# A change to a kernel

A Trainium2 kernel in raw Bass. Each change is traced through the code before it is run; then its result is given, and at the end why.

## The inputs

The reference program's inputs, by name, type and shape:

~~~text
x: float32 [16, 256, 512]
ctx_2048: float32 [16, 256, 512]
L0_attn_wq: float32 [512, 2048]
L0_attn_wk: float32 [512, 2048]
L0_attn_wv: float32 [512, 2048]
L0_attn_wo: float32 [2048, 512]
L0_xattn_gamma: float32 []
L0_ffn_router_w: float32 [512, 16]
L0_ffn_router_b: float32 [16]
L0_ffn_expert_w: float32 [512, 512]
L0_ffn_expert_b: float32 [512]
~~~

## The kernel

This version passes the check below. Parts that the changes do not touch are left out, as marked.

~~~python
import concourse.bass as bass
from concourse import mybir
from contextlib import ExitStack
import numpy as np
F32 = mybir.dt.float32
F32R = mybir.dt.float32r
BF16 = mybir.dt.bfloat16
I32 = mybir.dt.int32
ALU = mybir.AluOpType
ACT = mybir.ActivationFunctionType
AX = mybir.AxisListType
P = 128
B, L, D = 16, 256, 512
TILES = B * L // P
TB = L // P
CB = D // P
H, HD = 16, 128
HG = 4
# ... lines 19 to 21 left out
KBLK = 3
XH, XD = 8, 32
XPT = P // XD
E = 16
# ... lines 26 to 30 left out
CH_Q, CH_K, CH_V, CH_O = 0, CB, 2 * CB, 3 * CB
# ... lines 32 to 35 left out
def rstd_of_all(nc, act, dve, rstd, tmp, s_in, s_sqrt, s_step, turn=0, scale=1.0):
# ... lines 37 to 51 left out
def layer_norm_1(nc, x, w_all, xt, cst, wts):
    ident = cst["ident"]
# ... lines 54 to 56 left out
    with ctx:
        def sb(name, shape, dt):
            return ctx.enter_context(nc.sbuf_tensor(name, shape, dt))
        def sem(name):
            return ctx.enter_context(nc.semaphore(name))
        QUARTERS = 4
        per = TILES // QUARTERS
        pairs = B // 2
        x_all = sb("x_all", [P, TILES, D], F32)
        bn = sb("bn1", [P, TILES, 6], F32)
        mv = sb("mv1", [P, TILES, 2], F32)
        tmp = sb("rs_tmp1", [P, 2, TILES], F32)
        rstd = sb("rstd1", [P, TILES], F32)
        xn = sb("xn1", [P, 2, D], F32)
        parts = [sb(f"parts{i}", [P, 2, CB, L], F32R) for i in range(2)]
        ps = [ctx.enter_context(nc.psum_tensor(f"n1ps{i}", [P, CB, P], F32)) for i in range(2)]
        s_x = [sem(f"n1_x{i}") for i in range(QUARTERS)]
        s_const = sem("n1_const")
        s_bn, s_mv, s_var = sem("n1_bn"), sem("n1_mv"), sem("n1_var")
# ... lines 76 to 132 left out
            def normed(n):
                if n >= 2:
                    dve.wait_ge(s_tr, n - 1)
                nc.vector.tensor_scalar(xn[:, n % 2, :], x_all[:, n, :], mv[:, n, 0:1], rstd[:, n:n + 1],
                                        ALU.subtract, ALU.mult).then_inc(s_xn, 1)
# ... lines 138 to 191 left out
def self_attention(nc, x, w_all, rope, xt, x1, mv2, cst, wts):
    ident, identb, mask = cst["ident"], cst["identb"], cst["mask"]
    ctx = ExitStack()
    with ctx:
        def sb(name, shape, dt):
            return ctx.enter_context(nc.sbuf_tensor(name, shape, dt))
        def pb(name):
            return ctx.enter_context(nc.psum_tensor(name, [P, 512], F32))
        def sem(name):
            return ctx.enter_context(nc.semaphore(name))
# ... lines 202 to 210 left out
        prt = sb("prt", [P, 4, KBLK * P], F32)
# ... lines 212 to 215 left out
        nmx = sb("nmx", [P, 4, TB], F32)
        rsum = sb("rsum", [P, 4, TB], F32)
        rinv = sb("rinv", [P, 4, TB], F32)
        bn = sb("bn2", [P, 4, 6], F32)
        PJ = [pb(f"pj{i}") for i in range(3)]
        SC = [pb(f"sc{i}") for i in range(2)]
        TR = pb("tr")
        OB = [pb(f"ob{i}") for i in range(2)]
# ... lines 224 to 226 left out
        s_xi, s_xo = sem("a_xi"), sem("a_xo")
# ... lines 228 to 230 left out
        s_sc, s_nmx, s_exp = sem("a_sc"), sem("a_nmx"), sem("a_exp")
        s_ri, s_pr = sem("a_ri"), sem("a_pr")
        s_pt, s_pte, s_pv = sem("a_pt"), sem("a_pte"), sem("a_pv")
        s_ohi, s_olo = sem("a_ohi"), sem("a_olo")
        s_x1 = sem("a_x1")
        s_bn = sem("a_bn")
        block = ctx.enter_context(nc.Block())
        xv = x.rearrange("b (t p) d -> b p t d", p=P)
        PAIRS = B // 2
        UNITS = G * PAIRS
        STEPS = UNITS * 2 * HG
        SLOTS = 16
        FRAME = [("V", 0, 0), ("V", 0, 1), ("V", 0, 2), ("V", 0, 3), ("Q", 0, 2), ("K", 0, 2), ("O", -1, 0), ("O", -1, 1),
                 ("Q", 0, 3), ("K", 0, 3), ("O", -1, 2), ("O", -1, 3), ("Q", 1, 0), ("K", 1, 0), ("Q", 1, 1), ("K", 1, 1)]
        FIRST, LAST = -4, SLOTS * UNITS + 12
        at, number, place, count = {}, {}, {}, {"QK": 0, "V": 0, "O": 0}
        for s in range(FIRST, LAST):
            kind, ahead, i = FRAME[s % SLOTS]
# ... lines 249 to 284 left out
        def _(sp):
# ... lines 286 to 288 left out
            def load_raw(g, kind, c):
# ... lines 290 to 292 left out
                src = w_all[g, {"Q": CH_Q, "K": CH_K, "V": CH_V, "O": CH_O}[kind] + c]
                sp.dma_start(raw[:, i % 4, :], src).then_inc(s_raw[i % 4], 16)
            def load_xio(u):
                src = xv if u < PAIRS else x1
# ... lines 297 to 342 left out
        def _(pe):
# ... lines 344 to 353 left out
            def projection(kind, u, i):
                n, g = number[kind, u, i], u // PAIRS
                bank, xn = PJ[n % 3], xnt[u % 2]
# ... lines 357 to 360 left out
                for c in range(CB):
                    w = chunk_of(g, kind, c)
                    for xpart, wpart in ((0, whi), (0, wlo), (1, whi)):
                        moving = xn[:, xpart, c, :, :].rearrange("p b n -> p (b n)")
                        if kind == "V":
                            last = nc.tensor.matmul(bank[:, :], moving[:, i * P:(i + 1) * P], wpart[:, w, :],
                                                    start=(k == 0), stop=(k == 3 * CB - 1))
                        else:
                            last = nc.tensor.matmul(bank[:, :], wpart[:, w, i * HD:(i + 1) * HD], moving,
# ... lines 370 to 372 left out
            def out_projection(u, i):
# ... lines 374 to 378 left out
                for h in range(HG):
                    for k, (o, w) in enumerate(((ohi, whi), (ohi, wlo), (olo, whi))):
                        last = nc.tensor.matmul(PJ[n % 3][:, :], o[:, h, tok], w[:, CH_O + h, :],
                                                start=(h == 0 and k == 0), stop=(h == HG - 1 and k == 2))
                last.then_inc(s_blk, 1)
            def scores(a):
                u, h, b = a // 8, a % 8 // 2, a % 2
                pe.wait_ge(s_rot, place["K", u, h] + 1)
                if a >= 2:
                    pe.wait_ge(s_exp, 2 * a - 2)
                bank, qT, kT = SC[a % 2], qk[0][h][:, b, :], qk[1][h][:, b, :]
                nc.tensor.matmul(bank[:, 0:P], qT[:, 0:P], kT[:, 0:P], start=True, stop=False)
                nc.tensor.matmul(bank[:, 0:P], identb[:, :], mask[:, :], start=False, stop=True)
                nc.tensor.matmul(bank[:, P:3 * P], qT[:, P:2 * P], kT[:, 0:2 * P], start=True, stop=False)
                nc.tensor.matmul(bank[:, 2 * P:3 * P], identb[:, :], mask[:, :], start=False,
                                 stop=True).then_inc(s_sc, 1)
            def prob_transposes(a):
# ... lines 396 to 398 left out
                for k in range(KBLK):
                    last = nc.tensor.transpose(TR[:, k * P:(k + 1) * P], pr[:, a % 4, k * P:(k + 1) * P], ident[:, :])
                last.then_inc(s_pt, 1)
            def weigh(a):
                u, h, b = a // 8, a % 8 // 2, a % 2
                pe.wait_ge(s_pte, a + 1)
                pe.wait_ge(s_vev, place["V", u, 2 * b + 1] + 1)
                if b == 0 and a >= 4:
                    pe.wait_ge(s_olo, a // 2 - 1)
                bank, o = OB[h % 2], b * L
                hd, v = slice(h * HD, (h + 1) * HD), v_sb[u % 2]
                nc.tensor.matmul(bank[:, o:o + L], v[:, 2 * b, hd], prt[:, a % 4, 0:2 * P], start=True, stop=False)
                nc.tensor.matmul(bank[:, o + P:o + L], v[:, 2 * b + 1, hd], prt[:, a % 4, 2 * P:3 * P],
                                 start=False, stop=True).then_inc(s_pv, 1)
# ... lines 413 to 428 left out
        def _(act):
            def v_evac(u, i):
                act.wait_ge(s_blk, number["V", u, i] + 1)
                if u >= 2:
                    act.wait_ge(s_pv, 8 * (u - 1))
                nc.scalar.activation(v_sb[u % 2][:, i, :], PJ[number["V", u, i] % 3][:, :], ACT.Copy).then_inc(s_vev, 1)
            def exps(a):
                act.wait_ge(s_nmx, 2 * a + 2)
                if a >= 4:
                    act.wait_ge(s_pt, a - 3)
                for t in range(TB):
                    lo, hi = (0, P) if t == 0 else (P, 3 * P)
                    nc.scalar.activation(pr[:, a % 4, lo:hi], SC[a % 2][:, lo:hi], ACT.Exp, bias=nmx[:, a % 4, t:t + 1],
                                         accum_out=rsum[:, a % 4, t:t + 1]).then_inc(s_exp, 1)
            def pt_evac(a):
                act.wait_ge(s_pt, a + 1)
                if a >= 4:
                    act.wait_ge(s_pv, a - 3)
                nc.scalar.activation(prt[:, a % 4, :], TR[:, 0:KBLK * P], ACT.Copy).then_inc(s_pte, 1)
            def o_round(u, h):
                act.wait_ge(s_pv, 8 * u + 2 * h + 2)
                if u:
                    act.wait_ge(s_blk, number["O", u - 1, 3] + 1)
                nc.scalar.activation(ohi[:, h, :], OB[h % 2][:, :], ACT.Copy).then_inc(s_ohi, 1)
            def w_round(g, kind, c):
# ... lines 454 to 456 left out
                nc.scalar.activation(whi[:, chunk_of(g, kind, c), :], raw[:, i % 4, :], ACT.Copy).then_inc(s_whi, 1)
            for s in range(0, LAST + 1):
                if s - 1 in at and at[s - 1][0] == "V":
                    v_evac(*at[s - 1][1:])
                for ahead, h in ROUND_AT.get(s % SLOTS, ()):
                    if 0 <= s // SLOTS + ahead < UNITS:
                        o_round(s // SLOTS + ahead, h)
                if s % 2 and 0 <= (s - 3) // 2 < STEPS:
                    pt_evac((s - 3) // 2)
                if s % 2 == 0 and 0 <= s // 2 < STEPS:
                    exps(s // 2)
                for part in converted(s):
                    w_round(*part)
        @block.vector
        def _(dve):
            half = HD // 2
            def rope_mul(kind, u, h):
# ... lines 474 to 480 left out
                def table(rows, k):
                    return trig[rows, k, :].unsqueeze(1).broadcast_to([rows.stop - rows.start, 2, L])
                top, low = slice(0, half), slice(half, HD)
                nc.vector.tensor_tensor(ro, bank, table(slice(0, P), q), ALU.mult)
                nc.vector.tensor_tensor(sw[top], bank[low], table(low, q + 1), ALU.mult)
                nc.vector.tensor_tensor(sw[low], bank[top], table(top, q + 1), ALU.mult).then_inc(s_mul, 1)
            def residual(u, i):
                dve.wait_ge(s_xi, 32 * (u + 1))
                n = number["O", u, i]
                dve.wait_ge(s_blk, n + 1)
                row = xio[:, i // 2, i % 2, :]
                nc.vector.tensor_tensor(row, PJ[n % 3][:, :], row, ALU.add).then_inc(s_x1, 1)
                if u >= UNITS - PAIRS:
                    k = 4 * (u - (UNITS - PAIRS)) + i
                    dve.wait_ge(s_x1, 4 * u + i + 1)
                    nc.vector.bn_stats(bn[:, i, :], row).then_inc(s_bn, 1)
                    dve.wait_ge(s_bn, 2 * k + 1)
                    nc.vector.bn_aggr(mv2[:, k, :], bn[:, i, :]).then_inc(s_bn, 1)
            def maxima(a):
                dve.wait_ge(s_sc, a + 1)
                for t in range(TB):
                    lo, hi = (0, P) if t == 0 else (P, 3 * P)
                    nc.vector.tensor_reduce(nmx[:, a % 4, t:t + 1], SC[a % 2][:, lo:hi], AX.X, ALU.max,
                                            negate=True).then_inc(s_nmx, 1)
            def normalise(a):
                dve.wait_ge(s_exp, 2 * a + 2)
                nc.vector.reciprocal(rinv[:, a % 4, :], rsum[:, a % 4, :]).then_inc(s_ri, 1)
                dve.wait_ge(s_ri, a + 1)
                for t in range(TB):
                    lo, hi = (0, P) if t == 0 else (P, 3 * P)
                    nc.vector.tensor_scalar(pr[:, a % 4, lo:hi], pr[:, a % 4, lo:hi], rinv[:, a % 4, t:t + 1], None,
                                            ALU.mult).then_inc(s_pr, 1)
            def o_rest(u, h):
                dve.wait_ge(s_ohi, HG * u + h + 1)
                nc.vector.tensor_tensor(olo[:, h, :], OB[h % 2][:, :], ohi[:, h, :].bitcast(F32),
                                        ALU.subtract).then_inc(s_olo, 1)
            dve.wait_ge(s_trig, 16)
            for s in range(FIRST, LAST + 1):
                if s - 1 in at:
                    kind, u, i = at[s - 1]
                    if kind in "QK":
                        rope_mul(kind, u, i)
                    elif kind == "O":
                        residual(u, i)
                for ahead, h in REST_AT.get(s % SLOTS, ()):
                    if 0 <= s // SLOTS + ahead < UNITS:
                        o_rest(s // SLOTS + ahead, h)
                if s % 2 == 0 and 0 <= s // 2 < STEPS:
                    maxima(s // 2)
                if s % 2 and 0 <= (s - 1) // 2 < STEPS:
                    normalise((s - 1) // 2)
            dve.wait_ge(s_bn, 2 * TILES)
def cross_attention(nc, x1, ctx_in, gamma, sq, sk, mv2, mv3, x2, cst):
    ident = cst["ident"]
    ctx = ExitStack()
    with ctx:
        def sb(name, shape, dt):
            return ctx.enter_context(nc.sbuf_tensor(name, shape, dt))
        def pb(name):
            return ctx.enter_context(nc.psum_tensor(name, [P, 512], F32))
        def sem(name):
# ... lines 542 to 911 stand in the diff
    with ctx:
        def sb(name, shape, dt):
            return ctx.enter_context(nc.sbuf_tensor(name, shape, dt))
        def pb(name):
            return ctx.enter_context(nc.psum_tensor(name, [P, 512], F32))
        def sem(name):
            return ctx.enter_context(nc.semaphore(name))
        TE = TILES * E
        BITS = 30
        PER = TE // 4
        z = sb("z", [P, TILES, D], F32)
        ew = sb("ew", [P, CB, D], F32)
        ewp = [sb(f"ewp{i}", [P, CB, D], F32R) for i in range(2)]
        rw = sb("rw", [P, CB, E], F32)
        rwp = [sb(f"rwp{i}", [P, CB, E], F32R) for i in range(2)]
        eb = sb("eb", [P, D], F32)
        rb = sb("rb", [P, E], F32)
        tmp = sb("rs_tmp3", [P, 2, TILES], F32)
        rstd = sb("rstd3", [P, TILES], F32)
        xn = sb("xn3", [P, 2, D], F32)
        xp = [sb(f"xp{i}", [P, 2, CB * P], F32R) for i in range(2)]
        prob = sb("prob", [P, TILES, E], F32)
        rmax = sb("rmax", [P, TILES], F32)
        rinv = sb("rinv3", [P, TILES], F32)
        bits = sb("bits", [P, 2, E], I32)
        thr = sb("thr", [P, E], I32)
        add = sb("add", [P, E], I32)
        cand = sb("cand", [P, E], I32)
        taken = sb("taken", [P, TILES, E], BF16)
        equal = sb("equal", [P, TILES, E], BF16)
        count = sb("count", [P, E], F32)
# ... lines 943 to 945 left out
        hold = sb("hold4", [P, 1], F32)
        held_out = sb("held_out", [P, 2], F32)
        TR = [pb(f"f_tr{i}") for i in range(2)]
        ZB = [pb(f"f_z{i}") for i in range(2)]
        LB = pb("f_l")
        CN = pb("f_cn")
        TB2 = pb("f_tb")
# ... lines 953 to 962 left out
        s_soft, s_exp = sem("f_soft"), sem("f_exp")
        s_cand, s_cnt, s_srch = sem("f_cand"), sem("f_cnt"), sem("f_srch")
        s_pick, s_rank = sem("f_pick"), sem("f_rank")
        s_out, s_st = sem("f_out"), sem("f_st")
        block = ctx.enter_context(nc.Block())
        ov = out.rearrange("b (t p) d -> b p t d", p=P)
        def col(ap, n):
            return ap[:, bass.ds(n, 1), :].rearrange("p o d -> p (o d)")
# ... lines 971 to 973 left out
        def _(sp):
            sp.dma_start(ew[:, :, :], expert_w.rearrange("(c p) n -> p c n", p=P)).then_inc(s_w, 16)
            sp.dma_start(rw[:, :, :], router_w.rearrange("(c p) n -> p c n", p=P)).then_inc(s_w, 16)
            sp.dma_start(eb[:, :], expert_b.rearrange("(a n) -> a n", a=1).broadcast_to([P, D])).then_inc(s_b, 16)
            sp.dma_start(rb[:, :], router_b.rearrange("(a n) -> a n", a=1).broadcast_to([P, E])).then_inc(s_b, 16)
            def turn(b):
                sp.wait_ge(s_out, 2 * b + 2)
                sp.dma_start(ov[bass.ds(b, 1)].rearrange("o p t d -> (o p) t d"),
                             z[:, bass.ds(2 * b, 2), :]).then_inc(s_st, 16)
            turns(sp, B, turn)
            sp.wait_ge(s_st, 16 * B)
        def lookahead(eng, first, step):
            for t in range(2):
                first(t)
            for t in range(2):
                step(t, t, True)
            with eng.Fori(1, TILES // 2 - 1) as i:
# ... lines 991 to 997 left out
        def _(pe):
            pe.wait_ge(s_wlo, 2)
            def product(out_bank, t, w):
                k = 0
                for c in range(CB):
                    for a, b in ((0, 0), (0, 1), (1, 0)):
                        last = nc.tensor.matmul(out_bank, xp[t][:, a, c * P:(c + 1) * P], w[b][:, c, :],
# ... lines 1005 to 1007 left out
            def transposes(n, t):
# ... lines 1009 to 1012 left out
                for c in range(CB):
                    last = nc.tensor.transpose(TR[t][:, c * P:(c + 1) * P], xn[:, t, c * P:(c + 1) * P], ident[:, :])
                last.then_inc(s_tr, 1)
            def logits(n, t, more2):
                pe.wait_ge(s_lo, n + 1)
                product(LB[:, bass.ds(n * E, E)], t, rwp).then_inc(s_lg, 1)
# ... lines 1019 to 1021 left out
            def count_taken():
                for i in range(4):
                    last = nc.tensor.matmul(CN[:, 0:PER], ones[:, :], flat(taken[:, i * (TILES // 4):(i + 1) * (TILES // 4), :]),
                                            start=(i == 0), stop=(i == 3))
                last.then_inc(s_cnt, 1)
# ... lines 1027 to 1042 left out
        def _(act):
# ... lines 1044 to 1047 left out
            def split(n, t, more2):
                act.wait_ge(s_tr, n + 1)
                if not (isinstance(n, int) and n < 2):
                    act.wait_ge(s_lg, n - 1)
                nc.scalar.activation(xp[t][:, 0, :], TR[t][:, :], ACT.Copy).then_inc(s_hi, 1)
                act.wait_ge(s_lo, n + 1)
                nc.scalar.activation(z[:, at(n), :].rearrange("p o d -> p (o d)"), TR[t][:, :],
                                     ACT.Copy).then_inc(s_keep, 1)
# ... lines 1056 to 1089 left out
        def _(dve):
# ... lines 1091 to 1099 left out
            def normed(n, t):
                if not (isinstance(n, int) and n < 2):
                    dve.wait_ge(s_tr, n - 1)
                nc.vector.tensor_scalar(xn[:, t, :], x2[:, at(n), :].rearrange("p o d -> p (o d)"), mv3[:, at(n), 0],
                                        rstd[:, at(n)], ALU.subtract, ALU.mult).then_inc(s_xn, 1)
# ... lines 1105 to 1132 left out
            STEPS = 5
# ... lines 1134 to 1166 left out
            while shift < TILES:
                src, dst = run[a], run[1 - a]
# ... lines 1169 to 1184 left out
def decoder_layer(nc, x, ctx_in, w_all, gamma, router_w, router_b, expert_w, expert_b, rope, out):
    xt = nc.dram_tensor("xt_scratch", [B, P, 2, CB, L], F32).ap()
    x1 = nc.dram_tensor("x1_scratch", [B, P, TB, D], F32).ap()
    sq = nc.dram_tensor("sq_scratch", [2, 2, P, D], F32).ap()
    sk = nc.dram_tensor("sk_scratch", [2, 2, P, D], F32).ap()
    ctx = ExitStack()
    with ctx:
        def sb(name, shape, dt):
            return ctx.enter_context(nc.sbuf_tensor(name, shape, dt))
        cst = dict(ident=sb("ident", [P, P], F32), identb=sb("identb", [P, P], BF16), mask=sb("mask", [P, P], BF16),
                   ones=sb("ones", [P, P], BF16), tri=sb("tri", [P, P], BF16))
        mv2 = sb("mv2", [P, TILES, 2], F32)
        mv3 = sb("mv3", [P, TILES, 2], F32)
# ... lines 1198 to 1200 left out
            def sem(name):
                return weights.enter_context(nc.semaphore(name))
# ... lines 1203 to 1207 left out
        x2 = sb("x2", [P, TILES, D], F32)
# ... lines 1209 to 1240 left out
~~~

## The check

Each version is built for the chip and then run in the instruction-level simulator with its race detector on. The run must end, and the outputs must be finite and agree with the reference within bounds. A version can fail by a data race, a semaphore race, a deadlock, NaN or inf, wrong values, a read of memory that it has not written, or a refusal by the build. The simulator fills memory that was never written with NaN and refuses most reads of bytes that still belong to an earlier tile.

## Change 1, to the kernel above

~~~diff
--- before.py
+++ after.py
@@ -542,370 +542,323 @@
             return ctx.enter_context(nc.semaphore(name))
         PARTS = 3
         KS = PARTS * XD
+        KM = KS + 2
+        AHEAD = 6
+        RING = 5
+        STACKS = 3
+        STEPS = CB * TILES
         gam = sb("gam", [P, 1], F32)
         tmp = sb("rs_tmp2", [P, 2, TILES], F32)
         rstd = sb("rstd2", [P, TILES], F32)
-        cin = sb("cin", [P, 2, D], F32)
+        cin = sb("cin", [P, 4, D], F32)
         xn = sb("xn2", [P, D], F32)
         qp = sb("qp", [P, 2, D], F32R)
         kp = sb("kp", [P, 2, D], F32R)
-        qst = [sb(f"qst{i}", [P, XPT, D], F32R) for i in range(2)]
-        kst = [sb(f"kst{i}", [P, XPT, D], F32R) for i in range(2)]
+        qst = [sb(f"qst{i}", [P, XPT, D], F32R) for i in range(STACKS)]
+        kst = [sb(f"kst{i}", [P, XPT, D], F32R) for i in range(STACKS)]
         vt = sb("vt", [P, 2, CB, P], F32)
-        prt = [sb(f"xprt{i}", [P, XPT, CB, D], F32) for i in range(2)]
-        nmx = sb("xnmx", [P, 2, CB], F32)
-        nmp = sb("xnmp", [P, 2, CB, XD], F32R)
+        prt = [sb(f"xprt{i}", [P, XPT, D], F32) for i in range(RING)]
+        nmx = sb("xnmx", [P, 2, XPT * CB], F32)
+        mhi = sb("xmhi", [XPT * CB, P], F32R)
+        mlo = sb("xmlo", [XPT * CB, P], F32R)
         ones = sb("xones", [P, XD], F32)
         rq = sb("xrq", [P, CB * XPT], F32)
         rrep = sb("xrrep", [P, CB, P], F32)
-        osb = sb("xosb", [P, D], F32)
+        osb = [sb(f"xosb{i}", [P, D], F32) for i in range(2)]
         ssb = sb("xssb", [P, D], F32)
         onm = sb("xonm", [P, D], F32)
         bn = sb("bn3", [P, 6], F32)
-        agg = sb("agg3", [P, 2], F32)
-        hold = sb("hold3", [P, 1], F32)
         SC = [pb(f"xsc{i}") for i in range(2)]
         ST = [pb(f"xst{i}") for i in range(2)]
-        MB = pb("xmb")
+        MX = pb("xmx")
         OB = pb("xob")
         SU = pb("xsu")
         VB = pb("xvb")
         s_gam, s_var, s_sqrt, s_step = sem("x_gam"), sem("x_var"), sem("x_sqrt"), sem("x_step")
-        s_xi = [sem(f"x_xi{i}") for i in range(2)]
-        s_ci = [sem(f"x_ci{i}") for i in range(2)]
+        s_xi = [sem(f"x_xi{i}") for i in range(4)]
+        s_ci = [sem(f"x_ci{i}") for i in range(4)]
         s_qn, s_qhi, s_qlo = sem("x_qn"), sem("x_qhi"), sem("x_qlo")
         s_khi, s_klo = sem("x_khi"), sem("x_klo")
         s_qw, s_kw = sem("x_qw"), sem("x_kw")
-        s_st = [[sem(f"x_st{i}{k}") for k in range(2)] for i in range(2)]
+        s_st = [sem(f"x_st{i}") for i in range(STACKS)]
+        s_row = [sem(f"x_row{i}") for i in range(STACKS)]
         s_ones = sem("x_ones")
+        s_sc, s_mx = sem("x_sc"), sem("x_mx")
+        s_mt, s_mhi, s_mlo = sem("x_mt"), sem("x_mhi"), sem("x_mlo")
         s_vt, s_vte = sem("x_vt"), sem("x_vte")
-        s_sc = sem("x_sc")
-        s_mx = sem("x_mx")
-        s_nm = sem("x_nm")
-        s_mr = sem("x_mr")
-        s_row = sem("x_row")
-        s_ts = sem("x_ts")
-        s_exp = sem("x_exp")
-        s_pv = sem("x_pv")
-        s_oe = sem("x_oe")
-        s_sq = sem("x_sq")
-        s_ri = sem("x_ri")
-        s_rr = sem("x_rr")
-        s_rt = sem("x_rt")
-        s_on = sem("x_on")
-        s_x2 = sem("x_x2")
-        s_bn, s_mv = sem("x_bn"), sem("x_mv")
+        s_ts, s_exp = sem("x_ts"), sem("x_exp")
+        s_pv, s_add, s_su = sem("x_pv"), sem("x_add"), sem("x_su")
+        s_oe, s_se = sem("x_oe"), sem("x_se")
+        s_sq, s_ri, s_rr, s_rt = sem("x_sq"), sem("x_ri"), sem("x_rr"), sem("x_rt")
+        s_on, s_x2, s_bn = sem("x_on"), sem("x_x2"), sem("x_bn")
         block = ctx.enter_context(nc.Block())
         cv = ctx_in.rearrange("b (t p) d -> (b t) p d", p=P)
         x1v = x1.rearrange("b p t d -> b t p d")
-        def col(ap, n):
-            return ap[:, n, :] if isinstance(n, int) else ap[:, bass.ds(n, 1), :].rearrange("p o d -> p (o d)")
-        def all_tiles(eng, item, unroll=4):
-            item(0, 0, True, True, True)
-            item(1, 1, False, True, True)
-            with eng.Fori(1, 1 + (TILES - 4) // unroll) as i:
-                for k in range(unroll):
-                    item(unroll * i + (2 - unroll + k), k % 2, False, True, True)
-            item(TILES - 2, 0, False, True, False)
-            item(TILES - 1, 1, False, False, False)
-        def ahead(n, h, d, more):
-            return (n, h + d, True) if h + d < XPT else (n + 1, h + d - XPT, more)
-        def stacks(n, t):
-            per = 32 * PARTS
-            return per * (n // 2 + 1) if isinstance(n, int) else (per // 2) * (n - t) + per
-        def loads(n, t):
-            return 16 * (n // 2 + 1) if isinstance(n, int) else 8 * (n - t) + 16
+        FIRST, LAST = -4 * CB, CB * (TILES + 2)
+        def tile(n):
+            return 0 <= n < TILES
         @block.sync
         def _(sp):
             sp.dma_start(gam[:, :], gamma.rearrange("(a b) -> a b", a=1).broadcast_to([P, 1])).then_inc(s_gam, 16)
-            def load(n, t, b=None):
-                dst = x2[:, n, :] if isinstance(n, int) else x2[:, bass.ds(n, 1), :].rearrange("p o d -> p (o d)")
-                if isinstance(n, int):
-                    src, csrc = x1v[n // 2, t], cv[n]
-                else:
-                    src = x1v[bass.ds(b, 1), t].rearrange("o p d -> (o p) d")
-                    csrc = cv[bass.ds(n, 1)].rearrange("o p d -> (o p) d")
-                sp.dma_start(dst, src).then_inc(s_xi[t], 16)
-                sp.dma_start(cin[:, t, :], csrc).then_inc(s_ci[t], 16)
-            def write_parts(count, t):
-                sp.dma_start(sq[t].rearrange("h p d -> p h d"), qp[:, :, :].bitcast(F32)).then_inc(s_qw, 16)
-                sp.wait_ge(s_klo, count)
-                sp.dma_start(sk[t].rearrange("h p d -> p h d"), kp[:, :, :].bitcast(F32)).then_inc(s_kw, 16)
-            def parts_written(n):
-                sp.wait_ge(s_qw, 16 * n + 16)
-                sp.wait_ge(s_kw, 16 * n + 16)
-            def read_stacks(t, k):
-                hs = slice(2 * k, 2 * k + 2)
-                qv = sq[t].rearrange("h (j r) d -> h r j d", j=XPT)
-                kv = sk[t].rearrange("h (j r) d -> h r j d", j=XPT)
+            def load(m):
+                if m >= 4:
+                    sp.wait_ge(s_vt, m - 3)
+                    sp.wait_ge(s_klo, m - 3)
+                sp.dma_start(x2[:, m, :], x1v[m // 2, m % 2]).then_inc(s_xi[m % 4], 16)
+                sp.dma_start(cin[:, m % 4, :], cv[m]).then_inc(s_ci[m % 4], 16)
+            def write_parts(m):
+                sp.wait_ge(s_qlo, m + 1)
+                sp.dma_start(sq[m % 2].rearrange("h p d -> p h d"), qp[:, :, :].bitcast(F32)).then_inc(s_qw, 16)
+                sp.wait_ge(s_klo, m + 1)
+                sp.dma_start(sk[m % 2].rearrange("h p d -> p h d"), kp[:, :, :].bitcast(F32)).then_inc(s_kw, 16)
+            def read_stacks(m):
+                sp.wait_ge(s_qw, 16 * m + 16)
+                sp.wait_ge(s_kw, 16 * m + 16)
+                if m >= STACKS:
+                    sp.wait_ge(s_ts, 16 * (m - STACKS) + 16)
+                qv = sq[m % 2].rearrange("h (j r) d -> h r j d", j=XPT)
+                kv = sk[m % 2].rearrange("h (j r) d -> h r j d", j=XPT)
                 for c in range(PARTS):
                     rows = slice(XD * c, XD * (c + 1))
-                    sp.dma_start(qst[t][rows, hs, :].bitcast(F32), qv[c // 2][:, hs]).then_inc(s_st[t][k], 16)
-                    sp.dma_start(kst[t][rows, hs, :].bitcast(F32), kv[c % 2][:, hs]).then_inc(s_st[t][k], 16)
-            for t in range(2):
-                load(t, t)
-            for t in range(2):
-                sp.wait_ge(s_qlo, t + 1)
-                write_parts(t + 1, t)
-                parts_written(t)
-                for k in range(2):
-                    read_stacks(t, k)
-            def item(n, t, first, more, more2):
-                if more2:
-                    b = None if isinstance(n, int) else sp.snap((n - t) // 2 + 1)
-                    sp.wait_ge(s_vt, n + 1)
-                    sp.wait_ge(s_klo, n + 1)
-                    load(n + 2, t, b)
-                    sp.wait_ge(s_qlo, n + 3)
-                    for k in range(2):
-                        sp.wait_ge(s_st[t][k], stacks(n, t))
-                    write_parts(n + 3, t)
-                    parts_written(n + 2)
-                    for k in range(2):
-                        sp.wait_ge(s_ts, 16 * n + 8 * k + 8)
-                        read_stacks(t, k)
-            all_tiles(sp, item, 2)
+                    sp.dma_start(qst[m % STACKS][rows, :, :].bitcast(F32), qv[c // 2]).then_inc(s_st[m % STACKS], 16)
+                    sp.dma_start(kst[m % STACKS][rows, :, :].bitcast(F32), kv[c % 2]).then_inc(s_st[m % STACKS], 16)
+            def max_rows(m):
+                for k, (part, here) in enumerate(((mhi, s_mhi), (mlo, s_mlo))):
+                    sp.wait_ge(here, m + 1)
+                    row = qst[m % STACKS][KS + k:KS + k + 1, :, :].rearrange("o h (q n) -> o (h q) n", n=P)
+                    sp.dma_start(row.bitcast(F32), part[:, :].bitcast(F32)).then_inc(s_row[m % STACKS], 16)
+            for n in range(-4, TILES):
+                if tile(n + 2):
+                    read_stacks(n + 2)
+                if tile(n + 1):
+                    max_rows(n + 1)
+                if tile(n + 3):
+                    write_parts(n + 3)
+                if tile(n + 4):
+                    load(n + 4)
         @block.gpsimd
         def _(pool):
-            def split(n, t):
-                pool.wait_ge(s_ci[t], loads(n, t))
-                pool.wait_ge(s_kw, 16 * n)
-                pool.wait_ge(s_qhi, n + 1)
-                pool.wait_ge(s_qw, 16 * n)
+            def split(m):
+                pool.wait_ge(s_qhi, m + 1)
                 nc.gpsimd.tensor_tensor(qp[:, 1, :], xn[:, :], qp[:, 0, :].bitcast(F32),
                                         ALU.subtract).then_inc(s_qlo, 1)
-                nc.gpsimd.tensor_copy(kp[:, 0, :], cin[:, t, :]).then_inc(s_khi, 1)
-                pool.wait_ge(s_khi, n + 1)
-                nc.gpsimd.tensor_tensor(kp[:, 1, :], cin[:, t, :], kp[:, 0, :].bitcast(F32),
+                pool.wait_ge(s_khi, m + 1)
+                nc.gpsimd.tensor_tensor(kp[:, 1, :], cin[:, m % 4, :], kp[:, 0, :].bitcast(F32),
                                         ALU.subtract).then_inc(s_klo, 1)
-            for k, (dst, value) in enumerate(((kst[0][KS:P, :, :].bitcast(F32), 1.0), (ones[:, :], 1.0),
-                                              (kst[1][KS:P, :, :].bitcast(F32), 1.0),
-                                              (nmp[:, :, :, :].bitcast(F32), 0.0))):
-                nc.gpsimd.memset(dst, value).then_inc(s_ones, 1)
-                pool.wait_ge(s_ones, k + 1)
-            for t in range(2):
-                split(t, t)
-            def item(n, t, first, more, more2):
-                if more2:
-                    split(n + 2, t)
-            all_tiles(pool, item)
+            def pair_sum(n, k):
+                s = CB * n + 2 * k
+                a, b = prt[s % RING], prt[(s + 1) % RING]
+                pool.wait_ge(s_exp, 4 * (s + 1) + 4)
+                pool.wait_ge(s_pv, s + 1)
+                nc.gpsimd.tensor_tensor(a[:, :, :].rearrange("p h n -> p (h n)"), a[:, :, :].rearrange("p h n -> p (h n)"),
+                                        b[:, :, :].rearrange("p h n -> p (h n)"), ALU.add).then_inc(s_add, 1)
+            for i in range(STACKS):
+                nc.gpsimd.memset(kst[i][KS:KM, :, :].bitcast(F32), 1.0).then_inc(s_ones, 1)
+                pool.wait_ge(s_ones, i + 1)
+            nc.gpsimd.memset(ones[:, :], 1.0).then_inc(s_ones, 1)
+            for n in range(-3, TILES + 1):
+                if tile(n - 1):
+                    pair_sum(n - 1, 1)
+                if tile(n + 3):
+                    split(n + 3)
+                if tile(n):
+                    pair_sum(n, 0)
         @block.tensor
         def _(pe):
-            def early(n, h, k):
-                return isinstance(n, int) and 16 * n + 4 * h + k < 2
-            def scores(n, t, h, q):
-                if not early(n, h, q):
-                    pe.wait_ge(s_mx, 16 * n + 4 * h + q - 1)
-                nc.tensor.matmul(SC[q % 2][:, :], qst[t][0:KS, h, q * P:(q + 1) * P], kst[t][0:KS, h, :],
-                                 start=True, stop=True).then_inc(s_sc, 1)
-            def max_rows(n, t, h):
-                pe.wait_ge(s_nm, 8 * n + 2 * h + 2)
-                if not (isinstance(n, int) and n == 0 and h == 0):
-                    pe.wait_ge(s_row, 4 * n + h)
-                for q in range(CB):
-                    last = nc.tensor.matmul(MB[KS:P, q * P:(q + 1) * P], nmp[:, h % 2, q, :].bitcast(F32), ident[:, :],
-                                            start=True, stop=True)
-                last.then_inc(s_mr, 1)
-            def transposed_scores(n, t, h, c):
+            def scores(g, q):
+                m, h = g // CB, g % CB
+                if h == 0 and q == 0:
+                    pe.wait_ge(s_st[m % STACKS], 16 * 2 * PARTS * (m // STACKS + 1))
+                if 4 * g + q >= 2:
+                    pe.wait_ge(s_mx, 4 * g + q - 1)
+                nc.tensor.matmul(SC[q % 2][:, :], qst[m % STACKS][0:KS, h, q * P:(q + 1) * P],
+                                 kst[m % STACKS][0:KS, h, :], start=True, stop=True).then_inc(s_sc, 1)
+            def transposed_scores(s, h):
+                n, c = s // CB, s % CB
+                if c == 0 and h == 0:
+                    pe.wait_ge(s_row[n % STACKS], 32 * (n // STACKS + 1))
+                if 4 * s + h >= 2:
+                    pe.wait_ge(s_exp, 4 * s + h - 1)
+                nc.tensor.matmul(ST[h % 2][:, :], kst[n % STACKS][0:KM, h, c * P:(c + 1) * P],
+                                 qst[n % STACKS][0:KM, h, :], start=True, stop=True).then_inc(s_ts, 1)
+            def weigh(s):
+                n, c = s // CB, s % CB
+                pe.wait_ge(s_exp, 4 * s + 4)
+                pe.wait_ge(s_vte, n + 1)
                 if c == 0:
-                    pe.wait_ge(s_row, 4 * n + h + 1)
-                if not early(n, h, c):
-                    pe.wait_ge(s_exp, 16 * n + 4 * h + c - 1)
-                nc.tensor.matmul(ST[c % 2][:, :], kst[t][:, h, c * P:(c + 1) * P], qst[t][:, h, :],
-                                 start=True, stop=True).then_inc(s_ts, 1)
-            def output(n, t, c, banks=(0, 1)):
-                if c == 0 and 0 in banks:
-                    pe.wait_ge(s_exp, 16 * n + 16)
-                    pe.wait_ge(s_vte, n + 1)
-                    pe.wait_ge(s_oe, 2 * n)
-                for k in banks:
-                    for h in range(XPT):
-                        rows = slice(XD * h, XD * (h + 1))
-                        last = nc.tensor.matmul((OB, SU)[k][rows, :], (vt[:, t, c, rows], ones[:, :])[k],
-                                                prt[t][:, h, c, :], start=(c == 0), stop=(c == CB - 1))
-                if c == CB - 1 and 1 in banks:
-                    last.then_inc(s_pv, 1)
+                    pe.wait_ge(s_oe, n)
+                for h in range(XPT):
+                    rows = slice(XD * h, XD * (h + 1))
+                    last = nc.tensor.matmul(OB[rows, :], vt[:, n % 2, c, rows], prt[s % RING][:, h, :],
+                                            start=(c == 0), stop=(c == CB - 1))
+                last.then_inc(s_pv, 1)
+            def sums(n, k):
+                pe.wait_ge(s_add, 2 * n + k + 1)
+                if k == 0:
+                    pe.wait_ge(s_se, n)
+                for h in range(XPT):
+                    rows = slice(XD * h, XD * (h + 1))
+                    last = nc.tensor.matmul(SU[rows, :], ones[:, :], prt[(CB * n + 2 * k) % RING][:, h, :],
+                                            start=(k == 0), stop=(k == 1))
+                last.then_inc(s_su, 1)
+            def values(n):
+                pe.wait_ge(s_ci[n % 4], 16 * (n // 4 + 1))
+                if n >= 2:
+                    pe.wait_ge(s_ri, n - 1)
+                for c in range(CB):
+                    last = nc.tensor.transpose(VB[:, c * P:(c + 1) * P], cin[:, n % 4, c * P:(c + 1) * P], ident[:, :])
+                last.then_inc(s_vt, 1)
+            def max_transposes(n):
+                pe.wait_ge(s_mx, 16 * n + 16)
+                pe.wait_ge(s_mlo, n)
+                nc.tensor.transpose(MX[0:XPT * CB, 0:P], nmx[:, n % 2, :], ident[:, :]).then_inc(s_mt, 1)
             def sums_by_query(n):
-                pe.wait_ge(s_oe, 2 * n + 2)
+                pe.wait_ge(s_se, n + 1)
+                pe.wait_ge(s_vte, min(n + 2, TILES))
+                pe.wait_ge(s_on, n)
                 for q in range(CB):
                     last = nc.tensor.matmul(VB[:, q * XPT:(q + 1) * XPT], ssb[:, q * P:(q + 1) * P], ident[:, 0:P:XD],
                                             start=True, stop=True)
                 last.then_inc(s_sq, 1)
             def inverses(n):
                 pe.wait_ge(s_rr, n + 1)
+                pe.wait_ge(s_vte, min(n + 3, TILES))
                 for q in range(CB):
                     last = nc.tensor.transpose(VB[:, q * P:(q + 1) * P], rrep[:, q, :], ident[:, :])
                 last.then_inc(s_rt, 1)
-            pe.wait_ge(s_ones, 4)
-            pe.wait_ge(s_st[0][0], stacks(0, 0))
-            for h in range(2):
-                for q in range(CB):
-                    scores(0, 0, h, q)
-            max_rows(0, 0, 0)
-            OUT_AT = {(0, 3): (0, 0), (1, 1): (0, 1), (1, 3): (1, 0), (2, 1): (1, 1), (2, 2): (2, 0), (2, 3): (2, 1),
-                      (3, 1): (3, 0), (3, 3): (3, 1)}
-            def item(n, t, first, more, more2):
-                for h in range(XPT):
-                    n2, h2, there2 = ahead(n, h, 2, more)
-                    n1, h1, there1 = ahead(n, h, 1, more)
-                    if h2 % 2 == 0 and there2:
-                        t2 = t if n2 is n else 1 - t
-                        pe.wait_ge(s_st[t2][h2 // 2], stacks(n2, t2))
-                    for i in range(CB):
-                        if there2:
-                            scores(n2, t if n2 is n else 1 - t, h2, i)
-                        transposed_scores(n, t, h, i)
-                        if h == 0 and i == 0:
-                            pe.wait_ge(s_ci[t], loads(n, t))
-                            if not first:
-                                pe.wait_ge(s_x2, n - 1)
-                            for c in range(CB):
-                                last = nc.tensor.transpose(VB[:, c * P:(c + 1) * P], cin[:, t, c * P:(c + 1) * P],
-                                                           ident[:, :])
-                            last.then_inc(s_vt, 1)
-                        if i == 1 and there1:
-                            max_rows(n1, t if n1 is n else 1 - t, h1)
-                        if not first and (h, i) in OUT_AT:
-                            c, k = OUT_AT[h, i]
-                            output(n - 1, 1 - t, c, (k,))
-                        if not first and not (isinstance(n, int) and n == 1):
-                            if (h, i) == (1, 0):
-                                pe.wait_ge(s_vte, n + 1)
-                                sums_by_query(n - 2)
-                            if (h, i) == (2, 0):
-                                inverses(n - 2)
-            all_tiles(pe, item)
-            for c in range(CB):
-                output(TILES - 1, 1, c)
-            for n in (TILES - 2, TILES - 1):
-                pe.wait_ge(s_vte, TILES)
-                pe.wait_ge(s_x2, n + 1)
-                sums_by_query(n)
-                inverses(n)
+            def middle(n, c):
+                if c == 0:
+                    if tile(n - 1):
+                        sums(n - 1, 0)
+                    if tile(n):
+                        values(n)
+                if c == 1 and tile(n - 2):
+                    inverses(n - 2)
+                if c == 2:
+                    if tile(n - 1):
+                        sums(n - 1, 1)
+                    if tile(n + 1):
+                        max_transposes(n + 1)
+                if c == 3 and tile(n - 1):
+                    sums_by_query(n - 1)
+            pe.wait_ge(s_ones, STACKS + 1)
+            for s in range(FIRST, LAST):
+                for i in range(XPT):
+                    if 0 <= s + AHEAD < STEPS:
+                        scores(s + AHEAD, i)
+                    if 0 <= s < STEPS:
+                        transposed_scores(s, i)
+                    if i == 1:
+                        middle(s // CB, s % CB)
+                if 0 <= s - 1 < STEPS:
+                    weigh(s - 1)
         @block.scalar
         def _(act):
             rstd_of_all(nc, act, None, rstd, tmp, s_var, s_sqrt, s_step, scale=XSCALE)
-            def max_row(n, t, h):
-                act.wait_ge(s_mr, 4 * n + h + 1)
-                nc.scalar.activation(qst[t][KS:P, h, :], MB[KS:P, :], ACT.Copy).then_inc(s_row, 1)
-            def q_round(n):
-                act.wait_ge(s_qn, n + 1)
-                act.wait_ge(s_qw, 16 * n)
+            def q_round(m):
+                act.wait_ge(s_qn, m + 1)
+                act.wait_ge(s_qw, 16 * m)
                 nc.scalar.activation(qp[:, 0, :], xn[:, :], ACT.Copy).then_inc(s_qhi, 1)
-            for t in range(2):
-                q_round(t)
-            max_row(0, 0, 0)
+            def k_round(m):
+                act.wait_ge(s_ci[m % 4], 16 * (m // 4 + 1))
+                act.wait_ge(s_kw, 16 * m)
+                nc.scalar.activation(kp[:, 0, :], cin[:, m % 4, :], ACT.Copy).then_inc(s_khi, 1)
+            def exps(s, h):
+                act.wait_ge(s_ts, 4 * s + h + 1)
+                if h == 0 and s >= RING:
+                    old = s - RING
+                    act.wait_ge(s_pv, old + 1)
+                    if old % 2 == 0:
+                        act.wait_ge(s_su, old // 2 + 1)
+                    else:
+                        act.wait_ge(s_add, old // 2 + 1)
+                nc.scalar.activation(prt[s % RING][:, h, :], ST[h % 2][:, :], ACT.Exp).then_inc(s_exp, 1)
+            def v_evac(n):
+                act.wait_ge(s_vt, n + 1)
+                if n >= 2:
+                    act.wait_ge(s_pv, CB * (n - 1))
+                nc.scalar.activation(vt[:, n % 2, :, :].rearrange("p c n -> p (c n)"), VB[:, :],
+                                     ACT.Copy).then_inc(s_vte, 1)
+            def output_evac(n):
+                act.wait_ge(s_pv, CB * n + CB)
+                if n >= 2:
+                    act.wait_ge(s_on, n - 1)
+                nc.scalar.activation(osb[n % 2][:, :], OB[:, :], ACT.Copy).then_inc(s_oe, 1)
+            def sums_evac(n):
+                act.wait_ge(s_su, 2 * n + 2)
+                act.wait_ge(s_sq, n)
+                nc.scalar.activation(ssb[:, :], SU[:, :], ACT.Copy).then_inc(s_se, 1)
+            def max_round(n):
+                act.wait_ge(s_mt, n + 1)
+                if n >= 1:
+                    act.wait_ge(s_row[(n - 1) % STACKS], 32 * ((n - 1) // STACKS + 1))
+                nc.scalar.activation(mhi[:, :], MX[0:XPT * CB, 0:P], ACT.Copy).then_inc(s_mhi, 1)
             def repeat(n):
                 act.wait_ge(s_ri, n + 1)
+                act.wait_ge(s_rt, n)
                 nc.scalar.activation(rrep[:, :, :].rearrange("p q (h r) -> p (q h) r", r=XD),
                                      rq[:, :].unsqueeze(2).broadcast_to([P, CB * XPT, XD]), ACT.Copy).then_inc(s_rr, 1)
-            def output_evac(n):
-                act.wait_ge(s_pv, n + 1)
-                act.wait_ge(s_on, n)
-                nc.scalar.activation(ssb[:, :], SU[:, :], ACT.Copy).then_inc(s_oe, 1)
-                nc.scalar.activation(osb[:, :], OB[:, :], ACT.Copy).then_inc(s_oe, 1)
-            def item(n, t, first, more, more2):
-                if not first and not (isinstance(n, int) and n == 1):
-                    act.wait_ge(s_pv, n - 1)
+            WORK = {(0, 1): ((repeat, -2),), (0, 2): ((v_evac, 0),), (1, 0): ((output_evac, -1),), (1, 1): ((q_round, 3),),
+                    (1, 2): ((k_round, 3),), (2, 2): ((max_round, 1),), (2, 3): ((sums_evac, -1),)}
+            for s in range(FIRST, LAST):
+                n, c = s // CB, s % CB
                 for h in range(XPT):
-                    for c in range(CB):
-                        act.wait_ge(s_ts, 16 * n + 4 * h + c + 1)
-                        nc.scalar.activation(prt[t][:, h, c, :], ST[c % 2][:, :], ACT.Exp).then_inc(s_exp, 1)
-                        if (h, c) == (0, 1) and not first and not (isinstance(n, int) and n == 1):
-                            output_evac(n - 2)
-                        if (h, c) == (1, 3) and more2:
-                            q_round(n + 2)
-                        if (h, c) == (1, 2) and not first and not (isinstance(n, int) and n == 1):
-                            repeat(n - 2)
-                        if (h, c) == (0, 0):
-                            act.wait_ge(s_vt, n + 1)
-                            nc.scalar.activation(vt[:, t, :, :].rearrange("p c n -> p (c n)"), VB[:, :],
-                                                 ACT.Copy).then_inc(s_vte, 1)
-                        n1, h1, there1 = ahead(n, h, 1, more)
-                        if c == 2 and there1:
-                            max_row(n1, t if n1 is n else 1 - t, h1)
-            all_tiles(act, item)
-            for n in (TILES - 2, TILES - 1):
-                output_evac(n)
-                repeat(n)
+                    if 0 <= s < STEPS:
+                        exps(s, h)
+                    for do, d in WORK.get((c, h), ()):
+                        if tile(n + d):
+                            do(n + d)
         @block.vector
         def _(dve):
             nc.vector.tensor_scalar(tmp[:, 0, :], mv2[:, :, 1], EPS, None, ALU.add).then_inc(s_var, 1)
             dve.wait_ge(s_var, 1)
             rstd_of_all(nc, None, dve, rstd[:, :], tmp, s_var, s_sqrt, s_step, scale=XSCALE)
             dve.wait_ge(s_gam, 16)
-            nc.vector.memset(hold[:, :], 0.0).then_inc(s_x2, 1)
-            def normed(n, t):
-                dve.wait_ge(s_xi[t], loads(n, t))
-                dve.wait_ge(s_qlo, n)
-                i = slice(n, n + 1) if isinstance(n, int) else bass.ds(n, 1)
-                nc.vector.tensor_scalar(xn[:, :], col(x2, n), mv2[:, i, 0], rstd[:, i],
+            def normed(m):
+                dve.wait_ge(s_xi[m % 4], 16 * (m // 4 + 1))
+                dve.wait_ge(s_qlo, m)
+                nc.vector.tensor_scalar(xn[:, :], x2[:, m, :], mv2[:, m, 0:1], rstd[:, m:m + 1],
                                         ALU.subtract, ALU.mult).then_inc(s_qn, 1)
-            def maxima(n, h, banks):
-                for q in banks:
-                    dve.wait_ge(s_sc, 16 * n + 4 * h + q + 1)
-                    nc.vector.tensor_reduce(nmx[:, h % 2, q:q + 1], SC[q % 2][:, :], AX.X, ALU.max,
-                                            negate=True).then_inc(s_mx, 1)
-            def max_parts(n, h):
-                dve.wait_ge(s_mx, 16 * n + 4 * h + 4)
-                if not (isinstance(n, int) and n == 0 and h < 2):
-                    dve.wait_ge(s_mr, 4 * n + h - 1)
-                nc.vector.tensor_copy(nmp[:, h % 2, :, 0], nmx[:, h % 2, :]).then_inc(s_nm, 1)
-                dve.wait_ge(s_nm, 8 * n + 2 * h + 1)
-                nc.vector.tensor_tensor(nmp[:, h % 2, :, 1], nmx[:, h % 2, :], nmp[:, h % 2, :, 0].bitcast(F32),
-                                        ALU.subtract).then_inc(s_nm, 1)
+            def maximum(g, q):
+                m, h = g // CB, g % CB
+                dve.wait_ge(s_sc, 4 * g + q + 1)
+                if h == 0 and q == 0 and m >= 2:
+                    dve.wait_ge(s_mt, m - 1)
+                k = CB * h + q
+                nc.vector.tensor_reduce(nmx[:, m % 2, k:k + 1], SC[q % 2][:, :], AX.X, ALU.max,
+                                        negate=True).then_inc(s_mx, 1)
+            def max_rest(n):
+                dve.wait_ge(s_mhi, n + 1)
+                nc.vector.tensor_tensor(mlo[:, :], MX[0:XPT * CB, 0:P], mhi[:, :].bitcast(F32),
+                                        ALU.subtract).then_inc(s_mlo, 1)
             def one_over_sums(n):
                 dve.wait_ge(s_sq, n + 1)
+                dve.wait_ge(s_rr, n)
                 nc.vector.reciprocal(rq[:, :], VB[:, 0:CB * XPT]).then_inc(s_ri, 1)
             def output(n):
                 dve.wait_ge(s_rt, n + 1)
-                nc.vector.tensor_tensor(onm[:, :], osb[:, :], VB[:, :], ALU.mult).then_inc(s_on, 1)
+                nc.vector.tensor_tensor(onm[:, :], osb[n % 2][:, :], VB[:, :], ALU.mult).then_inc(s_on, 1)
             def residual(n):
                 dve.wait_ge(s_on, n + 1)
-                nc.vector.scalar_tensor_tensor(col(x2, n), onm[:, :], gam[:, 0:1], col(x2, n), ALU.mult,
+                nc.vector.scalar_tensor_tensor(x2[:, n, :], onm[:, :], gam[:, 0:1], x2[:, n, :], ALU.mult,
                                                ALU.add).then_inc(s_x2, 1)
             def statistics(n):
-                dve.wait_ge(s_x2, n + 2)
-                dve.wait_ge(s_mv, n)
-                nc.vector.memset(hold[:, :], 0.0)
-                nc.vector.bn_stats(bn[:, :], col(x2, n)).then_inc(s_bn, 1)
+                dve.wait_ge(s_x2, n + 1)
+                nc.vector.bn_stats(bn[:, :], x2[:, n, :]).then_inc(s_bn, 1)
             def mean_and_variance(n):
                 dve.wait_ge(s_bn, 2 * n + 1)
-                nc.vector.memset(hold[:, :], 0.0)
-                nc.vector.bn_aggr(agg[:, :], bn[:, :]).then_inc(s_bn, 1)
-            def keep_statistics(n):
-                dve.wait_ge(s_bn, 2 * n + 2)
-                nc.vector.tensor_copy(col(mv3, n), agg[:, :]).then_inc(s_mv, 1)
-            def between(n, t, h, k, first, more2):
-                work = {(1, 0): (one_over_sums,), (2, 0): (output,), (2, 1): (residual,), (3, 0): (statistics,),
-                        (3, 1): (mean_and_variance, keep_statistics)}
-                second = isinstance(n, int) and n == 1
-                if not first and not second:
-                    for do in work.get((h, k), ()):
-                        do(n - 2)
-                if more2 and (h, k) == (1, 1):
-                    normed(n + 2, t)
-            for t in range(2):
-                normed(t, t)
-            dve.wait_ge(s_ones, 4)
-            for h in range(2):
-                maxima(0, h, range(CB))
-                max_parts(0, h)
-            def item(n, t, first, more, more2):
-                for h in range(XPT):
-                    n2, h2, there2 = ahead(n, h, 2, more)
-                    for k in range(2):
-                        if there2:
-                            maxima(n2, h2, (2 * k, 2 * k + 1))
-                        if k == 1 and there2:
-                            max_parts(n2, h2)
-                        between(n, t, h, k, first, more2)
-            all_tiles(dve, item)
-            for n in (TILES - 2, TILES - 1):
-                one_over_sums(n)
-                for finish in (output, residual, statistics, mean_and_variance, keep_statistics):
-                    finish(n)
-            dve.wait_ge(s_mv, TILES)
+                nc.vector.bn_aggr(mv3[:, n, :], bn[:, :]).then_inc(s_bn, 1)
+            WORK = {(0, 0): ((normed, 3),), (2, 0): ((output, -2),), (2, 1): ((residual, -2),), (2, 2): ((max_rest, 1),),
+                    (3, 0): ((statistics, -2),), (3, 1): ((mean_and_variance, -2),), (3, 3): ((one_over_sums, -1),)}
+            for s in range(FIRST, LAST):
+                n, c = s // CB, s % CB
+                for q in range(XPT):
+                    if 0 <= s + AHEAD < STEPS:
+                        maximum(s + AHEAD, q)
+                    for do, d in WORK.get((c, q), ()):
+                        if tile(n + d):
+                            do(n + d)
+            dve.wait_ge(s_bn, 2 * TILES)
 def expert_mix(nc, router_w, router_b, expert_w, expert_b, mv3, x2, out, cst):
     ident, tri, ones = cst["ident"], cst["tri"], cst["ones"]
     ctx = ExitStack()
~~~

### Trace

1. The hunk, in order.
- Constants: `KM = 98`, `AHEAD = 6`, `RING = 5`, `STACKS = 3`, `STEPS = 128`.
- Buffers: `cin` has four slots, `qst`/`kst` three each, `prt` becomes five rings, `osb` two; `nmx` holds 16 columns, `mhi`/`mlo` are new; `nmp`, `agg` and `hold` go. Bank `MB` becomes `MX`.
- Semaphores: new `s_row[i]`, `s_mt`, `s_mhi`, `s_mlo`, `s_add`, `s_su`, `s_se`; `s_mr`, `s_nm`, `s_mv` go.
- SP: static loop of loads, part writes, stack reads and row DMAs.
- Pool: `split` loses three waits, and `pair_sum` is new.
- PE, ACT, DVE: static schedules over s = -16..135.

2. Space. New main terms: x2 65536, cin 8192, xn 2048, qp/kp 8192, stacks 49152, vt 4096, prt 40960, mhi/mlo 1024, rrep 2048, osb 4096, ssb/onm 4096: 189440 bytes. The old list gives 191488. It shrinks. PSUM stays at eight banks. The printed semaphores of this phase number about 47.

3. Is the DRAM scratch `sq[m % 2]` rewritten while `read_stacks(m-2)` is in flight? The old `s_st` waits are gone from SP. At n = 0 SP runs read_stacks(2), max_rows(1), write_parts(3). `max_rows(1)` waits `s_mhi >= 2`; that follows `s_mt`, `s_mx >= 32`, all scores of tile 1, and the PE wait on `s_st[1] >= 96`, six DMAs of 16. So tile 1's reads have landed before tile 3's write. For m < 2 there is no earlier read.

4. Pool's dropped waits. `split(m)` writes qp[:,1] after `s_qhi >= m+1`; `q_round` waited `s_qw >= 16*m`. It writes kp[:,1] after `s_khi`; `k_round` waited `s_kw >= 16*m` and `s_ci`. Both orders are carried through ACT. `xn` is rewritten only after `s_qlo >= m`. No Pool instruction here reads another core's Pool output from the previous one.

5. cin and the load semaphores. `load(4)` waits `s_vt >= 1` and `s_klo >= 1`, so PE and Pool are done with slot 0, and ACT through `s_khi`. `normed(0)` has passed its `s_xi[0]` wait, because klo follows qhi, which follows qn. Only one load per semaphore is in flight, as the Trainium skill's DMA page asks.

6. Max rows. `nmx[:, m%2, CB*h+q]` transposes into MX[0:16, 0:128], and the row view is `(h q) n`, the same order. Source [16,128] and destination [1,16,128] hold 2048 elements each; whether the builder accepts the extra unit dimension is not shown. kst rows 96 and 97 hold 1.0, qst rows 96 and 97 hold hi and lo, and K = 98 adds both. The destination steps within one partition, which agrees with the DMA rule on dim 0. Overwriting those rows needs tile m-3's transposed scores, waited in `read_stacks(m)`.
mhi is rewritten after `s_row[(n-1)%3]` reaches both DMAs' 32; mlo follows `s_mhi`. ACT and DVE both read MX: can they collide? `max_rest` waits `s_mhi >= n+1`, so they are serial, and the next transpose waits `s_mlo >= n`. `nmx` reuse at m = 2 waits `s_mt >= 1`.

7. SC and ST. For score 2, `s_mx >= 1` frees bank 0. For transposed score 2, `s_exp >= 1` does. The middle index j always waits j-1, so the two-bank alternation is kept.

8. The prt ring. exps(5) writes slot 0: it waits `s_pv >= 1` and `s_su >= 1` (sums(0,0) read slot 0). exps(6) writes slot 1: `s_pv >= 2`, `s_add >= 1`. pair_sum(0,0) overwrites prt[0] after `s_exp >= 8` and `s_pv >= 1`, so weigh(0) has read it. At the top, pair_sum(31,1) is s = 126, slots 1 and 2, with exp 512 and pv 127. PE's sums(31,1) waits `s_add >= 64`. Each pair covers two of the four key chunks; two sums cover all.

9. VB has three writers and readers on two engines. PE order in tile n: values(n) at c=0, inverses(n-2) at c=1, sums_by_query(n-1) at c=3.
values(1) has no `s_ri` wait; does v_evac(0) still read? weigh(0), issued earlier at s=1, waits `s_vte >= 1`. values(n) waits `s_ri >= n-1`, the last reader. inverses(n-2) waits `s_vte >= n+1`. sums_by_query(n-1) waits `s_on >= n-1`, so output(n-2) is done, and `s_vte`. Final: min clips to 32. No bank conflict opens.

10. OB, SU and the evacuation buffers. weigh c=0 waits `s_oe >= n`; sums k=0 waits `s_se >= n`; ssb waits `s_sq >= n`; osb[n%2] waits `s_on >= n-1`; vt[n%2] waits `s_pv >= 4(n-1)`; rrep waits `s_rt`, rq waits `s_rr`. The four heads write separate quadrants, so each `start` clears only its own.

11. DVE's tail. residual(n) waits `s_on`, bn_stats waits `s_x2 >= n+1` (the hold memset's extra count is gone and the number agrees), bn_aggr waits `s_bn >= 2n+1`. bn is rewritten by statistics(n) without a wait on aggr(n-1). This is a write after a read on one strict-FIFO queue, with many later maxima between whose `s_mx` PE consumes and returns through `s_sc`. Completion of the old read is thereby carried. The final wait is 64.

12. Deadlock, startup. SP: load(0), write_parts(0), load(1), read_stacks(0), write_parts(1), load(2), read_stacks(1), max_rows(0). normed(0) and q_round(0) sit in tile -3 and need only load(0). scores(0,0) at s=-6 needs read_stacks(0). scores(4,0) at s=-2 precedes max_transposes(0); it needs read_stacks(1), issued before max_rows(0) blocks. It moves on.

13. Deadlock, middle tile n. DVE's normed(n+3) at c=0 needs load(n+3), behind max_rows(n), write_parts(n+2) and values(n-1), all work of tile n-1. PE at 4n+2, i=1 needs g up to 4n+7, whose maxima DVE did at 4n+1. sums(n-1,1) needs pair_sum(n-1,1), first in Pool's iteration n, with exp 16n. exps(4n+7) needs sums(n,1), issued by PE at 4n+6. output_evac(n-1) at 4n+1 needs weigh(4n-1), issued at the end of 4n. scores(4m) at tile m-2, c=2 needs read_stacks(m), which needs tile m-3's `s_ts`. None points forward.

14. Deadlock, end. Tile 33 runs inverses(31), output, residual, statistics and aggregation; LAST = 136 includes it, and repeat(31) at its c=0.

15. Operand rules. The Pool operands are all SBUF; max_rest takes one PSUM input; transposes are fp32 to fp32; mhi and mlo are rounded to F32R by their writers.

16. Weighing. No fault was followed to a failure. The riskiest new access is Pool's in-place addition into `prt[s % RING]`, closed by `pool.wait_ge(s_pv, s + 1)`; next the scratch reuse, closed through `sp.wait_ge(here, m + 1)`. What stays open is the row DMA's unit dimension and the bn reuse. The forecast is a pass.

Verdict before the run: it passes the check (chance of passing: 82 in 100).

### Result

The version passed the check. It also gave the right result on a Trainium2 chip.

## Why change 1 passed

A near version failed with a data race:

~~~text
RaceCondition: Serialization hazard (Pool instruction with Q7 core 0 writing SBUF partitions 96-111 then Pool instruction with Q7 core 6 writing SBUF partitions 96-111): the earlier instruction is Pool instruction #337 and engine Pool is only synchronized with Pool instructions through #334 when the current instruction issues; two Q7 cores both reading, or both writing, the same 16 SBUF partitions at the same time can corrupt data and hang the Pool engine (seen on trn2 hardware). Make the Pool engine wait for the earlier instruction's completion before it issues the current one.
Earlier instruction:
[cut]
~~~

From that version to this one:

~~~diff
--- before.py
+++ after.py
@@ -655,4 +655,5 @@
             for i in range(STACKS):
                 nc.gpsimd.memset(kst[i][KS:KM, :, :].bitcast(F32), 1.0).then_inc(s_ones, 1)
+                pool.wait_ge(s_ones, i + 1)
             nc.gpsimd.memset(ones[:, :], 1.0).then_inc(s_ones, 1)
             for n in range(-3, TILES + 1):
~~~

The place most easily broken is Pool's start-up. `kst[i][KS:KM, :, :]` starts at partition 96 (KS = 3 * 32) and ends before 98. The settled rule is that a Pool compute instruction counts its Q7 cores from its operand's start partition, so core 0 serves 96-111 there. `ones[:, :]` starts at 0, so core 6 serves 96-111. The buffers differ, but the message's rule concerns two cores both writing the same 16 partitions at once, not the same bytes.

The GPSIMD page agrees that consecutive Pool instructions are no barrier between cores. In this version `pool.wait_ge(s_ones, i + 1)` follows each `kst` memset. The third wait, for 3, makes the last of them complete before the `ones` memset issues.

The near version lacks only that wait. Its message names core 0 and then core 6, both writing 96-111, which fits a `kst` memset followed by `ones`. Instruction #337 is likely the third `kst` memset, as Pool was synchronized only through #334. The printed Pool operands after that, in `split` and `pair_sum`, start at partition 0, so they keep one core map. The old kernel had the same protection in `pool.wait_ge(s_ones, k + 1)`.

The trace in hindsight. The forecast was right, but no step traced the Pool memsets. Step 4 asked only whether a Pool instruction "reads another core's Pool output", which leaves out two cores writing the same partitions. Step 16 ranked the `prt` addition as riskiest.

Step 11 is false in "with many later maxima between": maxima stop after s = 121, and aggr(28) runs at s = 123, so for n = 29, 30 and 31 none lie between. What closes the `bn` reuse is `dve.wait_ge(s_x2, n + 1)`: residual(n) is issued after aggr(n-1) on the strict-FIFO queue.

The pass settles that the builder accepts the row DMA's unit dimension, which step 6 left open, and reports no `bn` race. The byte, semaphore and schedule numbers recount correctly.

To carry over. When Pool instructions with different start partitions follow each other, map each one's Q7 cores from its own start and check for a completion wait wherever two different cores touch the same 16 partitions, even in different buffers.
